# A change to a kernel

A Trainium2 kernel in raw Bass. Each change is traced through the code before it is run; then its result is given, and at the end why.

## The inputs

From the reference program:

~~~python
kernel_name = 'mk_dlrm_tower_d1_rec_r8_2349a2'
~~~

The reference program's inputs, by name, type and shape:

~~~text
r_dense_features: float32 [512, 128]
ids: int32 [512, 26]
tbl_0: float32 [125000, 128]
tbl_1: float32 [12500, 128]
tbl_2: float32 [1250, 128]
tbl_3: float32 [1250, 128]
tbl_4: float32 [12500, 128]
tbl_5: float32 [1000, 128]
tbl_6: float32 [1000, 128]
tbl_7: float32 [1000, 128]
tbl_8: float32 [1250, 128]
tbl_9: float32 [12500, 128]
tbl_10: float32 [12500, 128]
tbl_11: float32 [1250, 128]
tbl_12: float32 [12500, 128]
tbl_13: float32 [12500, 128]
tbl_14: float32 [1250, 128]
tbl_15: float32 [12500, 128]
tbl_16: float32 [1000, 128]
tbl_17: float32 [1250, 128]
tbl_18: float32 [12500, 128]
tbl_19: float32 [1000, 128]
tbl_20: float32 [1250, 128]
tbl_21: float32 [1250, 128]
tbl_22: float32 [1250, 128]
tbl_23: float32 [1250, 128]
tbl_24: float32 [1000, 128]
tbl_25: float32 [1250, 128]
W_top1: float32 [607, 512]
b_top1: float32 [512]
W_top2: float32 [512, 256]
b_top2: float32 [256]
W_top3: float32 [256, 1]
~~~

## The kernel

This version passes the check below.

~~~python
from contextlib import ExitStack
import concourse.bass as bass
from concourse import mybir
F32 = mybir.dt.float32
F32R = mybir.dt.float32r
I32 = mybir.dt.int32
ALU = mybir.AluOpType
ACT = mybir.ActivationFunctionType
P = 128
BATCH, D, FIELDS = 512, 128, 26
H1, H2 = 512, 256
TILES = BATCH // P
SLOTS = FIELDS + 1
PITCH = 32
QUADS = P // PITCH
STEPS = -(-FIELDS // QUADS)
OC1, OC2 = H1 // P, H2 // P
HOT_ROWS = 1000
HOT = [5, 6, 7, 16, 19]
NHOT = len(HOT)
KT = 8
KP = HOT_ROWS // KT
KP_A = KP // 16 * 16
KS_ACT = [[4, 5, 6] if i % 2 == 0 else [4, 5] for i in range(NHOT)]
RUNS_DVE = [[(0, 2), (2, 4), (7, 8)] if i % 2 == 0 else [(0, 2), (2, 4), (6, 8)] for i in range(NHOT)]
RING = 3
EARLY = 1 + NHOT
SLOT_TABLES = HOT + [f for f in range(FIELDS) if f not in HOT]
COLD = SLOT_TABLES[NHOT:]
BATCHES, _slot = [], EARLY
while _slot < SLOTS:
    _end = min(SLOTS, 1 + QUADS * (-(-_slot // QUADS)))
    BATCHES.append((_slot, _end - _slot))
    _slot = _end
NB = len(BATCHES)
NB_DVE, NB_ACT = len(BATCHES[0::2]), len(BATCHES[1::2])
COLS = QUADS * FIELDS
PARTS = 4
BANKS = 2
PER_BANK = P // QUADS // PARTS // BANKS
BANK = 512
FOLD_DVE, FOLD_ACT = [0, 1], [2, 3]
def build(nc, ins, out):
    with ExitStack() as ctx:
        def sb(name, shape, dt=F32):
            return ctx.enter_context(nc.sbuf_tensor(name, shape, dt))
        def ps(name, shape):
            return ctx.enter_context(nc.psum_tensor(name, shape, F32))
        def sem(name):
            return ctx.enter_context(nc.semaphore(name))
        ids = sb("ids_sb", [P, TILES, FIELDS], I32)
        dense = sb("dense", [P, TILES, D])
        ident = sb("ident", [P, P])
        rows = sb("rows", [P, len(COLD), D])
        early = sb("early", [P, EARLY, BATCH])
        vecs = sb("vecs", [P, P, PITCH])
        dots = sb("dots", [P, STEPS, P])
        w1_dense = sb("w1_dense", [P, 2, H1])
        w1_fold = sb("w1_fold", [P, H1])
        w1_dots = sb("w1_dots", [P, STEPS, H1])
        w2 = sb("w2", [P, OC1, H2])
        w3 = sb("w3", [P, OC2])
        b1 = sb("b1", [P, OC1])
        b2 = sb("b2", [P, OC2])
        h1 = sb("h1", [P, OC1, P])
        h2 = sb("h2", [P, OC2, P])
        y = sb("y", [P, TILES])
        hot_ids = sb("hot_ids", [P, NHOT, BATCH], I32)
        table = sb("table", [P, NHOT, KT, D])
        table_hi = sb("table_hi", [P, NHOT, KT, D], F32R)
        table_lo = sb("table_lo", [P, NHOT, KT, D], F32R)
        row_id = sb("row_id", [P, KT])
        minus_row_id = sb("minus_row_id", [P, KT])
        distance = sb("distance", [P, 3, BATCH])
        one_hot = sb("one_hot", [P, RING, KT, BATCH], F32R)
        ps_dve = ps("ps_dve", [P, 4, P])
        ps_act = ps("ps_act", [P, 4, P])
        ps_gram = ps("ps_gram", [P, 2 * BANKS, BANK])
        ps_h_dve = ps("ps_h_dve", [P, OC1 // 2, P])
        ps_h_act = ps("ps_h_act", [P, OC1 // 2, P])
        ps_h2_dve, ps_h2_act = ps_gram[:, 0, 0:P], ps_gram[:, 1, 0:P]
        ps_y = ps_gram[:, 2, 0:1]
        ps_pick = ps_gram[:, 0:2, :]
        ps_ids = ps_gram[:, 2:4, :]
        s_ids = sem("s_ids")
        s_dense = sem("s_dense")
        s_hot_ids = [sem(f"s_hot_ids{i}") for i in range(2)]
        s_table = [sem(f"s_table{i}") for i in range(NHOT)]
        s_w1 = sem("s_w1")
        s_w2 = sem("s_w2")
        s_zero = sem("s_zero")
        s_ident = sem("s_ident")
        s_row_id = sem("s_row_id")
        s_minus = sem("s_minus")
        s_pad = sem("s_pad")
        s_w1_fold = sem("s_w1_fold")
        s_ps_ids = sem("s_ps_ids")
        s_distance = sem("s_distance")
        s_hi = sem("s_hi")
        s_lo = sem("s_lo")
        s_hot_dve = sem("s_hot_dve")
        s_hot_act = sem("s_hot_act")
        s_picked = sem("s_picked")
        s_pick_read = sem("s_pick_read")
        s_rows = [sem(f"s_rows{g}") for g in range(NB)]
        s_dense_tp = sem("s_dense_tp")
        s_tp = sem("s_tp")
        s_dve_read = sem("s_dve_read")
        s_act_read = sem("s_act_read")
        s_early = sem("s_early")
        s_gram = sem("s_gram")
        s_fold_dve = sem("s_fold_dve")
        s_fold_act = sem("s_fold_act")
        s_h1_dve = sem("s_h1_dve")
        s_h1_act = sem("s_h1_act")
        s_h2 = sem("s_h2")
        s_y = sem("s_y")
        s_h_dve_read = sem("s_h_dve_read")
        s_h_act_read = sem("s_h_act_read")
        s_h2_dve_read = sem("s_h2_dve_read")
        s_h2_act_read = sem("s_h2_act_read")
        s_y_read = sem("s_y_read")
        s_out = sem("s_out")
        DENSE_READ = 1
        def wait_reuse(eng, s, count):
            if not (isinstance(count, int) and count <= 0):
                eng.wait_ge(s, count)
        def steps_made(steps, i, n=0):
            return sum(len(x) for x in steps[:i]) + n
        def slots_block(g):
            s0, n = BATCHES[g]
            return vecs[:, :, s0:s0 + n].rearrange("d p f -> d f p")
        def fold_blocks(samples, part):
            src = ps_gram[:, part % 2 * BANKS:(part % 2 + 1) * BANKS, 0:PER_BANK * COLS].rearrange(
                "a k (g s c) -> a k g s c", g=PER_BANK, s=QUADS)
            dst = dots[:, :, :].rearrange("a j (h k g s) -> a h s k g j", h=PARTS, k=BANKS, g=PER_BANK)
            for s in samples:
                for q in range(QUADS):
                    steps = len(range(q, FIELDS, QUADS))
                    yield (dst[PITCH * q:PITCH * (q + 1), part, s, :, :, 0:steps],
                           src[PITCH * s:PITCH * (s + 1), :, :, s, q:FIELDS:QUADS])
        block = ctx.enter_context(nc.Block())
        @block.sync
        def _(sp):
            def load_table(i):
                whole = ins[f"tbl_{HOT[i]}"].rearrange("(p k) d -> p k d", k=KT)
                sp.dma_start(table[0:KP_A, i], whole[0:KP_A]).then_inc(s_table[i], 16)
                sp.dma_start(table[KP_A:KP, i], whole[KP_A:KP]).then_inc(s_table[i], 16)
            sp.dma_start(ids[:, :, :], ins["ids"].rearrange("(p t) f -> p t f", t=TILES)).then_inc(s_ids, 16)
            sp.dma_start(hot_ids[:, 0, :], ins["hot_ids"][0:1].partition_broadcast(P)).then_inc(s_hot_ids[0], 16)
            load_table(0)
            sp.dma_start(dense[:, :, :], ins["r_dense_features"].rearrange("(p t) d -> p t d", t=TILES)
                         ).then_inc(s_dense, 16)
            load_table(1)
            sp.dma_start(hot_ids[:, 1:, :], ins["hot_ids"][1:].partition_broadcast(P)).then_inc(s_hot_ids[1], 16)
            for i in range(2, NHOT):
                sp.wait_ge(s_hi, i - 1)
                load_table(i)
            sp.wait_ge(s_hi, NHOT - 1)
            sp.dma_start(w1_dense[:, :, :], ins["w1_dense"]).then_inc(s_w1, 16)
            sp.dma_start(w1_dots[:, :, :], ins["w1_dots"]).then_inc(s_w1, 16)
            sp.dma_start(b1[:, :], ins["b_top1"]).then_inc(s_w1, 16)
            sp.dma_start(w2[:, :, :], ins["W_top2"]).then_inc(s_w2, 16)
            sp.dma_start(b2[:, :], ins["b_top2"]).then_inc(s_w2, 16)
            sp.dma_start(w3[:, :], ins["W_top3"]).then_inc(s_w2, 16)
            sp.wait_ge(s_y_read, TILES)
            sp.dma_start(out.rearrange("(p t) o -> p (t o)", t=TILES), y[:, :]).then_inc(s_out, 16)
            sp.wait_ge(s_out, 16)
        @block.gpsimd
        def _(pool):
            nc.gpsimd.memset(ident[:, :], 0.0).then_inc(s_zero, 1)
            nc.gpsimd.iota(row_id[:, :], [[1, KT]], base=0, channel_multiplier=KT,
                           allow_small_or_imprecise_dtypes=True).then_inc(s_row_id, 1)
            pool.wait_ge(s_zero, 1)
            nc.gpsimd.affine_select(out=ident[:, :], in_=ident[:, :], compare_op=ALU.not_equal, fill=1.0,
                                    base=0, pattern=[[-1, P]], channel_multiplier=1).then_inc(s_ident, 1)
            pool.wait_ge(s_ids, 16)
            for t in range(TILES):
                for g, (s0, n) in enumerate(BATCHES):
                    if t >= 1:
                        pool.wait_ge(s_tp, (t - 1) * NB + g + 1)
                    for slot in range(s0, s0 + n):
                        f = SLOT_TABLES[slot - 1]
                        pool.indirect_dma_start(
                            out=rows[:, slot - EARLY, :], out_offset=None, in_=ins[f"tbl_{f}"],
                            in_offset=bass.IndirectOffsetOnAxis(ap=ids[:, t, f:f + 1], axis=0),
                        ).then_inc(s_rows[g], 16)
        @block.tensor
        def _(pe):
            def pick(i):
                pe.wait_ge(s_hi, i + 1)
                if i >= 2:
                    pe.wait_ge(s_pick_read, i - 1)
                for k in range(KT):
                    if k in KS_ACT[i]:
                        pe.wait_ge(s_hot_act, steps_made(KS_ACT, i, KS_ACT[i].index(k) + 1))
                    for n, (k0, _) in enumerate(RUNS_DVE[i]):
                        if k == k0:
                            pe.wait_ge(s_hot_dve, steps_made(RUNS_DVE, i, n + 1))
                    if k == 0:
                        pe.wait_ge(s_lo, i + 1)
                    for part in (table_hi, table_lo):
                        last = pe.matmul(ps_pick[:, i % 2, :], part[0:KP, i, k, :], one_hot[0:KP, i % RING, k, :],
                                         start=(part is table_hi and k == 0), stop=(part is table_lo and k == KT - 1))
                last.then_inc(s_picked, 1)
            def transposes(t, g):
                s0, n = BATCHES[g]
                pe.wait_ge(s_rows[g], t * (16 * n) + 16 * n)
                if g % 2 == 0:
                    bank = ps_dve
                    pe.wait_ge(s_dve_read, t * NB_DVE + (DENSE_READ + g // 2))
                else:
                    bank = ps_act
                    wait_reuse(pe, s_act_read, t * NB_ACT + g // 2)
                for k in range(n):
                    last = pe.transpose(bank[:, k, :], rows[:, s0 - EARLY + k, :], ident[:, :])
                last.then_inc(s_tp, 1)
            def dense_part(t):
                for bank, o0, s_read in ((ps_h_act, OC1 // 2, s_h_act_read), (ps_h_dve, 0, s_h_dve_read)):
                    wait_reuse(pe, s_read, t * (OC1 // 2))
                    for o in range(OC1 // 2):
                        pe.matmul(bank[:, o, :], w1_fold[:, (o0 + o) * P:(o0 + o + 1) * P],
                                  early[:, 0, bass.ds(t * P, P)], start=(o == 0), stop=False,
                                  skip_group_check=True)
            def pe_tile(t, following=True):
                def next_transposes(*batches):
                    for g in batches if following else ():
                        transposes(t + 1, g)
                pe.wait_ge(s_early, t + 1)
                pe.wait_ge(s_dve_read, t * NB_DVE + (DENSE_READ + NB_DVE))
                pe.wait_ge(s_act_read, t * NB_ACT + NB_ACT)
                wait_reuse(pe, s_y_read, t)
                for part in range(PARTS):
                    if part >= 2:
                        pe.wait_ge(s_fold_dve, t * PARTS + (part - 1))
                        pe.wait_ge(s_fold_act, t * PARTS + (part - 1))
                    for g in range(BANKS * PER_BANK):
                        p0 = QUADS * (part * BANKS * PER_BANK + g)
                        c0 = g % PER_BANK * COLS
                        last = pe.matmul(ps_gram[:, part % 2 * BANKS + g // PER_BANK, c0:c0 + COLS],
                                         vecs[:, p0:p0 + QUADS, :], vecs[:, p0:p0 + QUADS, 1:SLOTS],
                                         start=True, stop=True)
                    last.then_inc(s_gram, 1)
                next_transposes(0)
                pe.wait_ge(s_fold_dve, t * PARTS + PARTS)
                pe.wait_ge(s_fold_act, t * PARTS + PARTS)
                for bank, o0, s_done in ((ps_h_act, OC1 // 2, s_h1_act), (ps_h_dve, 0, s_h1_dve)):
                    for o in range(OC1 // 2):
                        for j in range(STEPS):
                            k = PITCH * min(QUADS, FIELDS - QUADS * j)
                            last = pe.matmul(bank[:, o, :], w1_dots[0:k, j, (o0 + o) * P:(o0 + o + 1) * P],
                                             dots[0:k, j, :], start=False, stop=(j == STEPS - 1),
                                             skip_group_check=True)
                    last.then_inc(s_done, 1)
                next_transposes(1, 2)
                for c in (2, 3, 0, 1):
                    pe.wait_ge(s_h_act_read if c >= 2 else s_h_dve_read, t * 2 + (c % 2 + 1))
                    for bank, o in ((ps_h2_act, 1), (ps_h2_dve, 0)):
                        last = pe.matmul(bank, w2[:, c, o * P:(o + 1) * P], h1[:, c, :],
                                         start=(c == 2), stop=(c == 1))
                        if c == 1:
                            last.then_inc(s_h2, 1)
                next_transposes(3)
                pe.wait_ge(s_h2_dve_read, t + 1)
                pe.wait_ge(s_h2_act_read, t + 1)
                for c in range(OC2):
                    last = pe.matmul(ps_y, h2[:, c, :], w3[:, c:c + 1], start=(c == 0), stop=(c == OC2 - 1))
                last.then_inc(s_y, 1)
                if following:
                    transposes(t + 1, 4)
                    dense_part(t + 1)
                next_transposes(*range(5, NB))
            pe.wait_ge(s_ident, 1)
            for i in range(NHOT):
                pick(i)
                if i == 0:
                    pe.wait_ge(s_dense, 16)
                    for t in range(TILES):
                        last = pe.transpose(ps_dve[:, t, :], dense[:, t, :], ident[:, :])
                    last.then_inc(s_dense_tp, 1)
                if i < NB:
                    transposes(0, i)
            for g in range(NHOT, NB):
                transposes(0, g)
            pe.wait_ge(s_pad, 1)
            pe.wait_ge(s_w1, 48)
            pe.wait_ge(s_w2, 48)
            pe.wait_ge(s_w1_fold, 1)
            dense_part(0)
            pe_tile(0)
            with pe.Fori(1, TILES - 1) as t:
                pe_tile(t)
            pe_tile(TILES - 1, following=False)
        @block.vector
        def _(dve):
            nc.vector.memset(vecs[:, :, EARLY:PITCH], 0.0).then_inc(s_pad, 1)
            dve.wait_ge(s_row_id, 1)
            def one_hots(i):
                dve.wait_ge(s_ps_ids, i + 1)
                if i >= RING:
                    dve.wait_ge(s_picked, i - RING + 1)
                for n, (k0, k1) in enumerate(RUNS_DVE[i]):
                    shape = [KP, k1 - k0, BATCH]
                    nc.vector.tensor_tensor(
                        one_hot[0:KP, i % RING, k0:k1, :],
                        ps_ids[0:KP, i % 2, :].unsqueeze(1).to_broadcast(shape),
                        row_id[0:KP, k0:k1].unsqueeze(2).to_broadcast(shape), ALU.is_equal).then_inc(s_hot_dve, 1)
                    if n == 0:
                        dve.wait_ge(s_hi, i + 1)
                        nc.vector.tensor_sub(table_lo[0:KP, i], table[0:KP, i],
                                             table_hi[0:KP, i].bitcast(F32)).then_inc(s_lo, 1)
            def read_transposed(t, g):
                dve.wait_ge(s_tp, t * NB + (g + 1))
                nc.vector.tensor_copy(slots_block(g), ps_dve[:, 0:BATCHES[g][1], :]).then_inc(s_dve_read, 1)
            one_hots(0)
            one_hots(1)
            dve.wait_ge(s_dense_tp, 1)
            nc.vector.tensor_copy(early[:, 0, :], ps_dve[:, :, :].rearrange("d t p -> d (t p)")
                                  ).then_inc(s_dve_read, 1)
            for i in range(2, NHOT):
                one_hots(i)
                if i % 2 == 0:
                    read_transposed(0, i - 2)
            dve.wait_ge(s_w1, 48)
            nc.vector.tensor_add(w1_fold[:, :], w1_dense[:, 0, :], w1_dense[:, 1, :]).then_inc(s_w1_fold, 1)
            dve.wait_ge(s_w2, 48)
            for g in range((NHOT - 1) // 2 * 2, NB, 2):
                read_transposed(0, g)
            def dve_tile(t, following=True):
                def read_next(*batches):
                    for g in batches if following else ():
                        if g % 2 == 0:
                            read_transposed(t + 1, g)
                for part in range(PARTS):
                    dve.wait_ge(s_gram, t * PARTS + (part + 1))
                    for dst, src in fold_blocks(FOLD_DVE, part):
                        last = nc.vector.tensor_copy(dst, src)
                    last.then_inc(s_fold_dve, 1)
                read_next(0)
                dve.wait_ge(s_h1_dve, t + 1)
                for o in range(OC1 // 2):
                    nc.vector.tensor_scalar(h1[:, o, :], ps_h_dve[:, o, :], b1[:, o:o + 1], 0.0,
                                            ALU.add, ALU.max).then_inc(s_h_dve_read, 1)
                read_next(1, 2)
                dve.wait_ge(s_h2, t * OC2 + OC2)
                nc.vector.tensor_scalar(h2[:, 0, :], ps_h2_dve, b2[:, 0:1], 0.0,
                                        ALU.add, ALU.max).then_inc(s_h2_dve_read, 1)
                read_next(3)
                dve.wait_ge(s_y, t + 1)
                nc.vector.tensor_copy(y[:, bass.ds(t, 1)], ps_y).then_inc(s_y_read, 1)
                read_next(*range(4, NB))
            dve_tile(0)
            with dve.Fori(1, TILES - 1) as t:
                dve_tile(t)
            dve_tile(TILES - 1, following=False)
        @block.scalar
        def _(act):
            act.wait_ge(s_row_id, 1)
            nc.scalar.mul(minus_row_id[:, :], row_id[:, :], -1.0).then_inc(s_minus, 1)
            def ids_to_psum(i):
                act.wait_ge(s_hot_ids[min(i, 1)], 16)
                if i >= 2:
                    act.wait_ge(s_hot_dve, steps_made(RUNS_DVE, i - 1))
                nc.scalar.copy(ps_ids[:, i % 2, :], hot_ids[:, i, :]).then_inc(s_ps_ids, 1)
            def read_picked(i):
                act.wait_ge(s_picked, i + 1)
                nc.scalar.copy(early[:, 1 + i, :], ps_pick[:, i % 2, :]).then_inc(s_pick_read, 1)
            def read_transposed(t, g):
                act.wait_ge(s_tp, t * NB + (g + 1))
                nc.scalar.copy(slots_block(g), ps_act[:, 0:BATCHES[g][1], :]).then_inc(s_act_read, 1)
            def place_early(t):
                act.wait_ge(s_gram, t * PARTS)
                nc.scalar.copy(vecs[:, :, 0:EARLY].rearrange("d p f -> d f p"),
                               early[:, :, bass.ds(t * P, P)]).then_inc(s_early, 1)
            def round_table(i):
                act.wait_ge(s_table[i], 32)
                nc.scalar.copy(table_hi[0:KP, i], table[0:KP, i]).then_inc(s_hi, 1)
            ids_to_psum(0)
            round_table(0)
            act.wait_ge(s_minus, 1)
            for i in range(NHOT):
                if i >= 1:
                    act.wait_ge(s_hot_act, steps_made(KS_ACT, i))
                for n, k in enumerate(KS_ACT[i]):
                    nc.scalar.activation(distance[0:KP, n, :], hot_ids[0:KP, i, :], ACT.Abs,
                                         bias=minus_row_id[0:KP, k:k + 1]).then_inc(s_distance, 1)
                if i + 1 < NHOT:
                    ids_to_psum(i + 1)
                if i >= RING:
                    act.wait_ge(s_picked, i - RING + 1)
                for n, k in enumerate(KS_ACT[i]):
                    act.wait_ge(s_distance, steps_made(KS_ACT, i, n + 1))
                    nc.scalar.activation(one_hot[0:KP, i % RING, k, :], distance[0:KP, n, :], ACT.Relu,
                                         bias=1.0, scale=-1.0).then_inc(s_hot_act, 1)
                if i + 1 < NHOT:
                    round_table(i + 1)
                if i >= 1:
                    read_picked(i - 1)
                if i >= 2 and i % 2 == 1:
                    read_transposed(0, i - 2)
            act.wait_ge(s_dve_read, DENSE_READ)
            act.wait_ge(s_pick_read, NHOT - 1)
            nc.scalar.copy(vecs[:, :, 0:NHOT].rearrange("d p f -> d f p"), early[:, 0:NHOT, 0:P])
            act.wait_ge(s_picked, NHOT)
            nc.scalar.copy(vecs[:, :, NHOT:EARLY].rearrange("d p f -> d (f p)"),
                           ps_pick[:, (NHOT - 1) % 2, 0:P]).then_inc(s_early, 1)
            read_picked(NHOT - 1)
            for g in range(NHOT // 2 * 2 - 1, NB, 2):
                read_transposed(0, g)
            act.wait_ge(s_pick_read, NHOT)
            act.wait_ge(s_w1, 48)
            act.wait_ge(s_w2, 48)
            def act_tile(t, following=True):
                def read_next(*batches):
                    for g in batches if following else ():
                        if g % 2 == 1:
                            read_transposed(t + 1, g)
                for part in range(PARTS):
                    act.wait_ge(s_gram, t * PARTS + (part + 1))
                    for dst, src in fold_blocks(FOLD_ACT, part):
                        last = nc.scalar.copy(dst, src)
                    last.then_inc(s_fold_act, 1)
                if following:
                    place_early(t + 1)
                act.wait_ge(s_h1_act, t + 1)
                for o in range(OC1 // 2, OC1):
                    nc.scalar.activation(h1[:, o, :], ps_h_act[:, o - OC1 // 2, :], ACT.Relu,
                                         bias=b1[:, o:o + 1]).then_inc(s_h_act_read, 1)
                read_next(1, 2)
                act.wait_ge(s_h2, t * OC2 + 1)
                nc.scalar.activation(h2[:, 1, :], ps_h2_act, ACT.Relu,
                                     bias=b2[:, 1:2]).then_inc(s_h2_act_read, 1)
                read_next(3, *range(4, NB))
            act_tile(0)
            with act.Fori(1, TILES - 1) as t:
                act_tile(t)
            act_tile(TILES - 1, following=False)
def lay_out(inputs):
    import numpy as np
    arrays = {n: np.ascontiguousarray(inputs[n])
              for n in ["r_dense_features", "ids"] + [f"tbl_{f}" for f in range(FIELDS)]}
    arrays["hot_ids"] = np.ascontiguousarray(
        arrays["ids"][:, HOT].reshape(P, TILES, NHOT).transpose(2, 1, 0).reshape(NHOT, BATCH))
    w1 = np.asarray(inputs["W_top1"])
    pairs = w1[D:D + SLOTS * (SLOTS - 1) // 2]
    row_of = {pair: r for r, pair in enumerate((a, b) for a in range(SLOTS) for b in range(a + 1, SLOTS))}
    vector = [0] + [1 + f for f in SLOT_TABLES]
    arrays["w1_dense"] = np.ascontiguousarray(np.stack([w1[:D], w1[-D:]], axis=1))
    w1_dots = np.zeros((P, STEPS, H1), w1.dtype)
    for b in range(1, SLOTS):
        j, q = divmod(b - 1, QUADS)
        for a in range(b):
            w1_dots[PITCH * q + a, j] = pairs[row_of[min(vector[a], vector[b]), max(vector[a], vector[b])]]
    arrays["w1_dots"] = w1_dots
    arrays["b_top1"] = np.ascontiguousarray(np.asarray(inputs["b_top1"]).reshape(OC1, P).T)
    arrays["b_top2"] = np.ascontiguousarray(np.asarray(inputs["b_top2"]).reshape(OC2, P).T)
    arrays["W_top2"] = np.ascontiguousarray(np.asarray(inputs["W_top2"]).reshape(OC1, P, H2).transpose(1, 0, 2))
    arrays["W_top3"] = np.ascontiguousarray(np.asarray(inputs["W_top3"]).reshape(OC2, P).T)
    return arrays
def kernel(**inputs):
    import concourse.bacc as bacc
    from concourse.bass_utils import run_bass_kernel_spmd
    nc = bacc.Bacc("TRN2", target_bir_lowering=False, num_devices=1)
    arrays = lay_out(inputs)
    ins = {n: nc.dram_tensor(f"in_{n}", a.shape, mybir.dt.from_np(a.dtype), kind="ExternalInput").ap()
           for n, a in arrays.items()}
    out = nc.dram_tensor("out_y", (BATCH, 1), F32, kind="ExternalOutput").ap()
    build(nc, ins, out)
    r = run_bass_kernel_spmd(nc, [{f"in_{n}": a for n, a in arrays.items()}], core_ids=[0])
    return r.results[0]["out_y"]
~~~

## The check

Each version is built for the chip and then run in the instruction-level simulator with its race detector on. The run must end, and the outputs must be finite and agree with the reference within bounds. A version can fail by a data race, a semaphore race, a deadlock, NaN or inf, wrong values, a read of memory that it has not written, or a refusal by the build. The simulator fills memory that was never written with NaN and refuses most reads of bytes that still belong to an earlier tile. The race detector takes semaphore waits and drains, with what follows from them, as order. Queue order serves between TensorE's matmuls and transposes, except in the row-tile case below; on another engine it does not order a compute instruction's write after an earlier compute instruction's read, whatever the distance. It also counts as data races, when nothing orders them, two engines on one PSUM bank and 32-partition quadrant, reads included; two matmuls from different row tiles of one tiling mode into one bank and quadrant; and two Pool instructions in which different Q7 cores both read or both write the same 16 partitions, the cores being counted from each operand's start partition. A wait on an engine's compute instruction covers its earlier compute instructions. Most reads of SBUF or PSUM bytes last written under another tensor's name are refused, padding included.

## Change 1, to the kernel above

~~~diff
--- before.py
+++ after.py
@@ -65,7 +65,10 @@
         h1 = sb("h1", [P, OC1, P])
         h2 = sb("h2", [P, OC2, P])
         y = sb("y", [P, TILES])
-        hot_ids = sb("hot_ids", [P, NHOT, BATCH], I32)
+        hot_ids = sb("hot_ids", [NHOT, BATCH], I32)
+        hot_ids_r = sb("hot_ids_r", [NHOT, BATCH], F32R)
+        ones_row = sb("ones_row", [NHOT, NHOT, P])
+        ones_row_r = sb("ones_row_r", [NHOT, NHOT, P], F32R)
         table = sb("table", [P, NHOT, KT, D])
         table_hi = sb("table_hi", [P, NHOT, KT, D], F32R)
         table_lo = sb("table_lo", [P, NHOT, KT, D], F32R)
@@ -84,7 +87,7 @@
         ps_ids = ps_gram[:, 2:4, :]
         s_ids = sem("s_ids")
         s_dense = sem("s_dense")
-        s_hot_ids = [sem(f"s_hot_ids{i}") for i in range(2)]
+        s_hot_ids = sem("s_hot_ids")
         s_table = [sem(f"s_table{i}") for i in range(NHOT)]
         s_w1 = sem("s_w1")
         s_w2 = sem("s_w2")
@@ -94,6 +97,10 @@
         s_minus = sem("s_minus")
         s_pad = sem("s_pad")
         s_w1_fold = sem("s_w1_fold")
+        s_ones = sem("s_ones")
+        s_ones_row = sem("s_ones_row")
+        s_ones_row_r = sem("s_ones_row_r")
+        s_hot_ids_r = sem("s_hot_ids_r")
         s_ps_ids = sem("s_ps_ids")
         s_distance = sem("s_distance")
         s_hi = sem("s_hi")
@@ -147,12 +154,11 @@
                 sp.dma_start(table[0:KP_A, i], whole[0:KP_A]).then_inc(s_table[i], 16)
                 sp.dma_start(table[KP_A:KP, i], whole[KP_A:KP]).then_inc(s_table[i], 16)
             sp.dma_start(ids[:, :, :], ins["ids"].rearrange("(p t) f -> p t f", t=TILES)).then_inc(s_ids, 16)
-            sp.dma_start(hot_ids[:, 0, :], ins["hot_ids"][0:1].partition_broadcast(P)).then_inc(s_hot_ids[0], 16)
+            sp.dma_start(hot_ids[:, :], ins["hot_ids"]).then_inc(s_hot_ids, 16)
             load_table(0)
             sp.dma_start(dense[:, :, :], ins["r_dense_features"].rearrange("(p t) d -> p t d", t=TILES)
                          ).then_inc(s_dense, 16)
             load_table(1)
-            sp.dma_start(hot_ids[:, 1:, :], ins["hot_ids"][1:].partition_broadcast(P)).then_inc(s_hot_ids[1], 16)
             for i in range(2, NHOT):
                 sp.wait_ge(s_hi, i - 1)
                 load_table(i)
@@ -168,6 +174,11 @@
             sp.wait_ge(s_out, 16)
         @block.gpsimd
         def _(pool):
+            nc.gpsimd.memset(ones_row[:, :, :], 1.0).then_inc(s_ones, 1)
+            pool.wait_ge(s_ones, 1)
+            nc.gpsimd.affine_select(out=ones_row[:, :, :], in_=ones_row[:, :, :], compare_op=ALU.is_equal, fill=0.0,
+                                    base=0, pattern=[[-1, NHOT], [0, P]], channel_multiplier=1
+                                    ).then_inc(s_ones_row, 1)
             nc.gpsimd.memset(ident[:, :], 0.0).then_inc(s_zero, 1)
             nc.gpsimd.iota(row_id[:, :], [[1, KT]], base=0, channel_multiplier=KT,
                            allow_small_or_imprecise_dtypes=True).then_inc(s_row_id, 1)
@@ -187,6 +198,9 @@
                         ).then_inc(s_rows[g], 16)
         @block.tensor
         def _(pe):
+            def spread_ids(i):
+                pe.matmul(ps_ids[:, i % 2, :], ones_row_r[:, i, :], hot_ids_r[:, :],
+                          start=True, stop=True).then_inc(s_ps_ids, 1)
             def pick(i):
                 pe.wait_ge(s_hi, i + 1)
                 if i >= 2:
@@ -270,9 +284,15 @@
                     transposes(t + 1, 4)
                     dense_part(t + 1)
                 next_transposes(*range(5, NB))
+            pe.wait_ge(s_ones_row_r, 1)
+            pe.wait_ge(s_hot_ids_r, 1)
+            spread_ids(0)
+            spread_ids(1)
             pe.wait_ge(s_ident, 1)
             for i in range(NHOT):
                 pick(i)
+                if i + 2 < NHOT:
+                    spread_ids(i + 2)
                 if i == 0:
                     pe.wait_ge(s_dense, 16)
                     for t in range(TILES):
@@ -293,6 +313,8 @@
             pe_tile(TILES - 1, following=False)
         @block.vector
         def _(dve):
+            dve.wait_ge(s_ones_row, 1)
+            nc.vector.tensor_copy(ones_row_r[:, :, :], ones_row[:, :, :]).then_inc(s_ones_row_r, 1)
             nc.vector.memset(vecs[:, :, EARLY:PITCH], 0.0).then_inc(s_pad, 1)
             dve.wait_ge(s_row_id, 1)
             def one_hots(i):
@@ -355,13 +377,10 @@
             dve_tile(TILES - 1, following=False)
         @block.scalar
         def _(act):
+            act.wait_ge(s_hot_ids, 16)
+            nc.scalar.copy(hot_ids_r[:, :], hot_ids[:, :]).then_inc(s_hot_ids_r, 1)
             act.wait_ge(s_row_id, 1)
             nc.scalar.mul(minus_row_id[:, :], row_id[:, :], -1.0).then_inc(s_minus, 1)
-            def ids_to_psum(i):
-                act.wait_ge(s_hot_ids[min(i, 1)], 16)
-                if i >= 2:
-                    act.wait_ge(s_hot_dve, steps_made(RUNS_DVE, i - 1))
-                nc.scalar.copy(ps_ids[:, i % 2, :], hot_ids[:, i, :]).then_inc(s_ps_ids, 1)
             def read_picked(i):
                 act.wait_ge(s_picked, i + 1)
                 nc.scalar.copy(early[:, 1 + i, :], ps_pick[:, i % 2, :]).then_inc(s_pick_read, 1)
@@ -375,17 +394,15 @@
             def round_table(i):
                 act.wait_ge(s_table[i], 32)
                 nc.scalar.copy(table_hi[0:KP, i], table[0:KP, i]).then_inc(s_hi, 1)
-            ids_to_psum(0)
             round_table(0)
             act.wait_ge(s_minus, 1)
             for i in range(NHOT):
                 if i >= 1:
                     act.wait_ge(s_hot_act, steps_made(KS_ACT, i))
+                act.wait_ge(s_ps_ids, i + 1)
                 for n, k in enumerate(KS_ACT[i]):
-                    nc.scalar.activation(distance[0:KP, n, :], hot_ids[0:KP, i, :], ACT.Abs,
+                    nc.scalar.activation(distance[0:KP, n, :], ps_ids[0:KP, i % 2, :], ACT.Abs,
                                          bias=minus_row_id[0:KP, k:k + 1]).then_inc(s_distance, 1)
-                if i + 1 < NHOT:
-                    ids_to_psum(i + 1)
                 if i >= RING:
                     act.wait_ge(s_picked, i - RING + 1)
                 for n, k in enumerate(KS_ACT[i]):
~~~

### Trace

1. The hunks in order.
- SBUF: `hot_ids` shrinks to `[NHOT, BATCH]`. New are `hot_ids_r` (F32R), `ones_row` and `ones_row_r` of `[5, 5, 128]`.
- Semaphores: `s_hot_ids` becomes a single one. New are `s_ones`, `s_ones_row`, `s_ones_row_r` and `s_hot_ids_r`.
- Sync: one DMA fills `hot_ids`; the two broadcasts go.
- Pool: memset and affine_select on `ones_row`, placed ahead of `ident`.
- Tensor: `spread_ids(i)` writes `ps_ids[:, i % 2, :]` (ps_gram banks 2 and 3) and increments `s_ps_ids`. It is called for 0 and 1 up front, then for i+2 after `pick(i)`.
- Vector: copies `ones_row` to `ones_row_r` first.
- Scalar: rounds `hot_ids` to `hot_ids_r`. `ids_to_psum` goes, with its waits on `s_hot_ids[...]` and `s_hot_dve`. The distance activations read `ps_ids[0:KP, i % 2, :]` after `act.wait_ge(s_ps_ids, i + 1)`.

2. Space and new writers. `hot_ids` took 5*512*4 = 10240 bytes per partition. The four tensors now take 2048 + 2048 + 2560 + 2560 = 9216, so the total falls. First writers: `hot_ids` by the DMA, waited with 16. `hot_ids_r` is written by ACT and waited by PE. `ones_row` is written by Pool and waited by DVE through `s_ones_row`. `ones_row_r` is written by DVE and waited by PE. Each new name is written in full before its first read.

3. Does the selector hold the right values? The affine value is p - i, for pattern `[[-1, NHOT], [0, P]]` and `channel_multiplier=1`. Where it equals 0 the 1.0 stays, elsewhere fill 0.0. So slice i has ones on partition i only. `lhsT` is [5, 128] and `rhs` [5, 512], and the product puts row i of the ids on all 128 partitions. The ids index tables of 1000 rows, so they are at most 999. The output is 512 fp32, exactly one bank. `pool.wait_ge(s_ones, 1)` separates the memset from the in-place select. Values and shapes close.

4. Is the overwrite of a ps_ids bank ordered? `spread_ids(2)` writes bank 2 again after `pick(0)`. `pick(0)` waits `s_hot_act` for 3 steps and `s_hot_dve` for 3 runs. The DVE runs are the direct readers of the bank, so 3 covers them. ACT's readers are the three distance activations. Each Relu sits behind `act.wait_ge(s_distance, ...)`, up to 3, so `s_hot_act` at 3 implies that they finished. For i = 1 the counts are 5 and 6, and `spread_ids(3)` follows. For i = 2 they are 8 and 9, and `spread_ids(4)` follows. i = 3 and 4 spread nothing. The removed `s_hot_dve` wait is thus replaced by the waits inside `pick`.

5. Can it hang? `spread_ids(0)` and `spread_ids(1)` need Pool's select, DVE's copy and ACT's copy, none of which waits on PE. ACT at i = 2 needs `s_ps_ids` 3, hence `pick(0)`, which needs `s_hi` 1, `s_lo` 1 and both one-hot sets of i = 0, all made earlier. ACT at i = 3 needs `pick(1)`, whose `s_hi` 2 comes from `round_table(1)` at i = 0. Between them PE runs `transposes(0, 0)`, which waits `s_dve_read` 1, given by DVE after `one_hots(1)`. ACT at i = 4 needs `pick(2)`: `s_hi` 3 is made at i = 1, and `s_pick_read` 1 comes from `read_picked(0)` at i = 1. DVE's `one_hots(4)` waits `s_picked` 2 and `s_ps_ids` 5, both given by work ahead of `transposes(0, 2)`. No cycle appears.

6. Are the two readers of one bank kept apart? In the earlier version ACT read the SBUF `hot_ids` for its distances and only wrote ps_ids, before DVE's read. Now at i = 0:
- DVE: `dve.wait_ge(s_ps_ids, i + 1)` with 1, then `tensor_tensor(... ps_ids[0:KP, 0, :] ...)`.
- ACT: `act.wait_ge(s_ps_ids, i + 1)` with 1, then `activation(distance[0:KP, n, :], ps_ids[0:KP, 0, :] ...)` three times.

Both read partitions 0 to 124 of ps_gram bank 2, hence all four quadrants. The Trainium skill's PSUM page says that two different engines on one bank and quadrant collide even when both only read, ScalarE against VectorE included, and that colliding readers mostly get wrong data.

7. Does any other line order them? From ACT to DVE, after DVE's first run, `dve.wait_ge(s_hi, i + 1)` waits on `round_table(0)`. That stands before ACT's distances and says nothing of their end. DVE never waits on `s_distance` or `s_hot_act`. Its wait on `s_picked` appears only for i >= 3 and names pick i-3. From DVE to ACT, ACT's waits before the distances of i = 0 are `s_table[0]`, `s_minus` and `s_ps_ids`. None is incremented by DVE's `is_equal`; the removed `s_hot_dve` wait covered set i - 2 only. So both orders and an overlap are possible.

8. A middle and the last trip. At i = 2 both wait for `s_ps_ids` 3 and read bank 2; DVE has runs (0,2), (2,4), (7,8) and ACT has k = 4, 5, 6. At i = 4 both wait for 5. ACT's `s_picked` wait for i >= 3 comes after its distances. The pair is unordered on every trip.

9. Other pairs on these banks. PE's `spread_ids(1)` writes bank 3 while ACT and DVE read bank 2, which are different banks. `pick` writes banks 0 and 1, read by ACT behind `s_picked`. The first gram matmul into banks 2 and 3 comes after `pick(4)`, whose waits cover all one-hots. These close.

10. Weighing. Operands look legal, values come out right and no wait cycle was found. The one fault is ACT and DVE reading the same ps_ids bank and quadrants with no order. The detector counts that from the waits, on any schedule, first at i = 0. The forecast is a data race, as a PSUM bank conflict.

Verdict before the run: it fails with a data race (chance of passing: 3 in 100).

### Result

The version failed with a data race.

~~~text
PsumBankConflict: PSUM bank conflict (core 0): Activation READ(ps_gram) and the earlier DVE READ(ps_gram) both use PSUM bank 4, partitions 0-31, and nothing orders them: the earlier instruction is DVE instruction #3 and engine Activation is only synchronized with DVE instructions through #1.
Prior Instruction I-935 : DVE TensorTensor wait:S[s_ps_ids]>=1 out=[dt.float32r@one_hot_set:[[12288, 125], [1, 1024]]] in=[dt.float32@ps_gram_set+1024:[[2048, 125], [0, 2], [1, 512]], dt.float32@row_id_set:[[8, 125], [1, 2], [0, 512]]] op=AluOpType.is_equal  update:S[s_hot_dve]++1
Current Instruction I-1161 : ACT Activation wait:S[s_ps_ids]>=1 out=[dt.float32@distance_set:[[1536, 125], [1, 512]]] in=[dt.float32@ps_gram_set+1024:[[2048, 125], [1, 512]], dt.float32@minus_row_id_set+4:[[8, 125], [1, 1]], 1, 0] func=ActivationFunctionType.Abs  update:S[s_distance]++1
~~~

## Trying a fix

Steps 6 to 8 found this fault. PSUM bank 4 is their ps_gram bank 2; I-935 is DVE instruction #3, the first `is_equal`, and I-1161 is ACT's first distance. Synchronization through #1 covers only the `ones_row_r` copy. DVE has to wait for ACT's distances of each set.

~~~diff
--- before.py
+++ after.py
@@ -320,4 +320,5 @@
             def one_hots(i):
                 dve.wait_ge(s_ps_ids, i + 1)
+                dve.wait_ge(s_distance, steps_made(KS_ACT, i + 1))
                 if i >= RING:
                     dve.wait_ge(s_picked, i - RING + 1)
~~~

The new wait asks for 3, 5, 8, 10 and 13 distances, so DVE reads each bank after ACT. For i up to 2, ACT's next read of that bank follows `spread_ids(i + 2)`, hence `pick(i)` and its `s_hot_dve` wait. The risk is a cycle: at i = 4 ACT first needs `pick(2)` and `transposes(0, 1)`, which need only `one_hots(2)` and earlier DVE work. No cycle results. A hidden fault in the new f32r matmul or Pool select remains possible, but a pass is likely. Chance of passing: 88 in 100.

The patched version passed the check.

The pass confirms that the simulator finds no conflict or hang with the added wait; the patched version was not run on a chip. The patch cures the fault, giving up the overlap of a set's distances with its `is_equal` runs and `table_lo` subtraction.

"DVE has to wait" is too strong: ACT could wait for DVE instead. "which need only `one_hots(2)` and earlier DVE work" holds for DVE alone; `pick(2)` also needs ACT's `s_hi` 3, `s_pick_read` 1 and `s_hot_act` 8.

## Why change 1 failed

The deciding rule stands in the check and in the Trainium skill's PSUM page: two engines on one bank and quadrant conflict, read against read included. Before the change ACT took its distances from SBUF `hot_ids`, so DVE was the only reader of the ids in the bank.

A chip would be harmed when the reads overlap, which the shared semaphore does not prevent: the PSUM page measures PSUM_COLLISION, status 1004 and mostly wrong data for this pairing.

The trace in hindsight. Step 6 decided it, and step 7 closed the ways out by testing the waits between ACT and DVE.

Step 7 has one false list: "ACT's waits before the distances of i = 0 are `s_table[0]`, `s_minus` and `s_ps_ids`". There are five: `s_hot_ids` and `s_row_id` come first. Neither is incremented by DVE, so the conclusion holds.

The selector of step 3 and the overwrite order of step 4 rest on lines that the patched version keeps, and its pass bears both out for the simulator. There ACT's distances also reach `pick` through `s_distance` and `s_hot_dve`, so that the `s_hot_act` wait alone orders the overwrite after them follows from the code, not from the pass. The patched version also ends without a hang, with one wait more than step 5 followed. The failing run names only the pair of i = 0; the later trips of step 8 follow from the code.

To carry over. When a change moves an operand from SBUF into a PSUM bank that another engine already reads, check that waits, direct or through other engines, order the two readers one way or the other: a shared wait on the producer orders neither against the other, and unordered ScalarE and VectorE accesses to one bank and quadrant conflict, reads included.
